# A change to a kernel

A Trainium2 kernel in raw Bass. Each change is traced through the code before it is run; then its result is given, and at the end why.

## The inputs

From the reference program:

~~~python
kernel_name = 'mk_dlrm_tower_d1_rec_r8_62ba59'
~~~

The reference program's inputs, by name, type and shape:

~~~text
dense_ctx: float32 [512, 16]
ids: int32 [512, 32]
tbl_0: float32 [1250, 16]
tbl_1: float32 [125000, 16]
tbl_2: float32 [125000, 16]
tbl_3: float32 [1000, 16]
tbl_4: float32 [1000, 16]
tbl_5: float32 [12500, 16]
tbl_6: float32 [12500, 16]
tbl_7: float32 [1250, 16]
tbl_8: float32 [12500, 16]
tbl_9: float32 [12500, 16]
tbl_10: float32 [12500, 16]
tbl_11: float32 [12500, 16]
tbl_12: float32 [12500, 16]
tbl_13: float32 [125000, 16]
tbl_14: float32 [12500, 16]
tbl_15: float32 [1250, 16]
tbl_16: float32 [125000, 16]
tbl_17: float32 [12500, 16]
tbl_18: float32 [1250, 16]
tbl_19: float32 [1250, 16]
tbl_20: float32 [1000, 16]
tbl_21: float32 [125000, 16]
tbl_22: float32 [125000, 16]
tbl_23: float32 [12500, 16]
tbl_24: float32 [1000, 16]
tbl_25: float32 [1250, 16]
tbl_26: float32 [1000, 16]
tbl_27: float32 [12500, 16]
tbl_28: float32 [1250, 16]
tbl_29: float32 [1000, 16]
tbl_30: float32 [1250, 16]
tbl_31: float32 [12500, 16]
W_top1: float32 [208, 512]
b_top1: float32 [512]
W_top2: float32 [512, 256]
b_top2: float32 [256]
W_top3: float32 [256, 1]
L0_rec_W0: float32 [32, 32, 64]
L0_rec_W1: float32 [32, 64, 64]
L0_rec_W2: float32 [32, 64, 64]
~~~

## The kernel

This version passes the check below.

~~~python
from contextlib import ExitStack
import numpy as np
import concourse.bass as bass
from concourse import mybir
F32 = mybir.dt.float32
BF16 = mybir.dt.bfloat16
I32 = mybir.dt.int32
ALU = mybir.AluOpType
ACT = mybir.ActivationFunctionType
AX_X = mybir.AxisListType.X
B, M, D, H = 512, 32, 16, 64
P = 128
NT = B // P
CH = 512
DC = CH // P
PAIR = 2 * CH
NPAIR = D * P // PAIR
OUT1, OUT2, NCTX = 512, 256, 16
T1 = 5
T2 = M * H // P
PARTS = 3
POOL_TILES = ((3, 6, 8, 10, 12, 14), (1, 3, 5, 7, 9, 11, 13, 14))
POOL_SLOTS = max(len(x) for x in POOL_TILES)
DVE_SLOTS = 5
BC_SLOTS = 3
GATHERS_FIRST = 20
TURN_AFTER = 9
def fill_order():
    order = []
    for j in range(2):
        order += [("bc", j, t) for t in range(T2)]
        order += [("rep", j + 1, 0)] + [("shift", j + 1, t) for t in range(T1)]
    return order + [("none", 2, 0)] * (-len(order) % BC_SLOTS)
FILLS = fill_order()
REAL_FILLS = [x for x in FILLS if x[0] != "none"]
FIRST_FILLS = 1 + T1
COPIES = [x for x in FILLS if x[0] in ("bc", "rep")]
DVE_TILES = [[t for t in range(T2) if t not in POOL_TILES[j]] for j in range(2)]
DVE_PRODUCTS = [(layer, j, t) for j in range(2) for layer, ts in (("L2", range(T2)), ("L3", DVE_TILES[j]))
                for t in ts]
POOL_PRODUCTS = [(j, t) for j in range(2) for t in POOL_TILES[j]]
assert len(DVE_PRODUCTS) % DVE_SLOTS == 0
assert all(T2 - 1 in DVE_TILES[j] for j in range(2))
def interaction_tower(nc, ids, tables, sel, ident, w0a, w0b, w1, w2, ctx_t,
                      wt1, bt1, wt2, bt2, wt3, out):
    with ExitStack() as ctx:
        def sb(name, shape, dt=F32):
            return ctx.enter_context(nc.sbuf_tensor(name, shape, dt))
        def sem(name):
            return ctx.enter_context(nc.semaphore(name))
        idx = sb("idx", [P, M], I32)
        emb = sb("emb", [P, M, D])
        sel_sb = sb("sel_sb", [PARTS * M, sel.shape[1]], BF16)
        id_sb = sb("id_sb", [P, P])
        x_hi = sb("x_hi", [P, CH], BF16)
        x_mid = sb("x_mid", [P, CH], BF16)
        x_lo = sb("x_lo", [P, CH], BF16)
        x_rest = sb("x_rest", [P, CH])
        xp = sb("xp", [PARTS * M, 2, PAIR], BF16)
        x_rep = sb("x_rep", [P, PAIR])
        x_bc = sb("x_bc", [P, T2, PAIR])
        xk1 = sb("xk1", [P, PAIR])
        xk2 = sb("xk2", [P, PAIR])
        z1 = sb("z1", [P, T1, PAIR])
        z = sb("z", [P, DVE_SLOTS, PAIR])
        zp = sb("zp", [P, POOL_SLOTS, PAIR])
        relu = sb("relu", [P, 2, CH])
        sums = sb("sums", [P, 2, 3, B])
        w0_sb = sb("w0_sb", [P, T1, H])
        w0b_sb = sb("w0b_sb", [P, T1 - 1, H])
        w1_sb = sb("w1_sb", [P, T2, H])
        w2_sb = sb("w2_sb", [P, T2, H])
        wt1a_sb = sb("wt1a_sb", [P, OUT1])
        wt1b_sb = sb("wt1b_sb", [H + NCTX, OUT1])
        wt2_sb = sb("wt2_sb", [P, OUT1 // P, OUT2])
        wt3_sb = sb("wt3_sb", [P, OUT2 // P])
        bt1_sb = sb("bt1_sb", [P, OUT1 // P])
        bt2_sb = sb("bt2_sb", [P, OUT2 // P])
        h_a = sb("h_a", [P, B])
        h_b = sb("h_b", [H + NCTX, B])
        h1 = x_bc[:, 0:2, :].rearrange("p a (c b) -> p (a c) b", b=B)
        h2 = x_bc[:, 2, :].rearrange("p (c b) -> p c b", b=B)
        upper = x_bc[0:H, 3:5, :].rearrange("p a (c b) -> p (a c) b", b=B)[:, 0:3, :]
        y_sb = x_bc[0:1, 5, 0:B]
        acc = ctx.enter_context(nc.psum_tensor("acc", [P, 2, CH], F32))
        bc = ctx.enter_context(nc.psum_tensor("bc", [P, BC_SLOTS, PAIR], F32))
        s_idx = sem("idx_loaded")
        s_go = sem("gathers_may_start")
        s_gathered = sem("rows_gathered")
        s_const = sem("x_constants_loaded")
        s_w = sem("layer_weights_loaded")
        s_wt = sem("tower_weights_loaded")
        s_w0 = sem("w0_folded")
        s_turned = sem("rows_turned")
        s_hi = sem("hi_split")
        s_rest = sem("rest_left")
        s_mid = sem("mid_split")
        s_lo = sem("lo_split")
        s_xp = [sem(f"parts_in_place_{j}") for j in range(2)]
        s_fill = sem("psum_filled")
        s_copy = sem("replica_copied")
        s_z1 = sem("layer1_products")
        s_z = sem("products_by_vector")
        s_zp = sem("products_by_gpsimd")
        s_used = sem("vector_products_used")
        s_layer1 = sem("layer1_accumulated")
        s_xk = {n: sem(f"xk{n}_ready") for n in (1, 2)}
        s_relu = {n: sem(f"relu{n}_ready") for n in (1, 2, 3)}
        s_sum = sem("dims_summed")
        s_fold = sem("pairs_folded")
        s_upper = sem("upper_moved")
        s_h = sem("tower_input_ready")
        s_m1 = sem("tower1_accumulated")
        s_h1 = sem("tower1_ready")
        s_m2 = sem("tower2_accumulated")
        s_h2 = sem("tower2_ready")
        s_m3 = sem("tower3_accumulated")
        s_y = sem("y_ready")
        s_out = sem("out_written")
        block = ctx.enter_context(nc.Block())
        def filled(r, kind, j, t=0):
            return FIRST_FILLS + r * len(REAL_FILLS) + REAL_FILLS.index((kind, j, t)) + 1
        def copied(r, kind, j, t=0):
            return 1 + r * len(COPIES) + COPIES.index((kind, j, t)) + 1
        def product(r, layer, j, t):
            return r * len(DVE_PRODUCTS) + DVE_PRODUCTS.index((layer, j, t)) + 1
        def pool_product(r, j, t):
            return r * len(POOL_PRODUCTS) + POOL_PRODUCTS.index((j, t)) + 1
        def product1(r, j, t):
            return T1 * (2 * r + j) + t + 1
        def parts(r, j):
            return 16 * 2 * PARTS * (r + 1 + j // 2)
        def used(r, layer, j, t):
            return DVE_SLOTS + product(r, layer, j, t)
        def pair(r, j):
            return 2 * r + j + 1
        def fill_slot(kind, j, t=0):
            return FILLS.index((kind, j, t)) % BC_SLOTS
        def product_slot(layer, j, t):
            return DVE_PRODUCTS.index((layer, j, t)) % DVE_SLOTS
        def rows_of(t):
            return P if t < T1 - 1 else M
        @block.sync
        def _(sp):
            def load_indices(tile):
                sp.dma_start(idx[:], ids.rearrange("(t p) f -> t p f", p=P)[tile]).then_inc(s_idx, 16)
            def place_parts(j):
                for n, part in enumerate((x_hi, x_mid, x_lo)):
                    for c in range(2):
                        q = (2 * j + c) * M
                        sp.dma_start(xp[n * M:(n + 1) * M, j, c * CH:(c + 1) * CH],
                                     part[q:q + M, :]).then_inc(s_xp[j], 16)
            load_indices(0)
            sp.dma_start(sel_sb[:], sel).then_inc(s_const, 16)
            sp.dma_start(id_sb[:], ident).then_inc(s_const, 16)
            sp.dma_start(w0_sb[:, 0:T1 - 1, :], w0a[:, 0:T1 - 1, :]).then_inc(s_w, 16)
            sp.dma_start(w0_sb[0:M, T1 - 1, :], w0a[0:M, T1 - 1, :]).then_inc(s_w, 16)
            sp.dma_start(w0b_sb[:], w0b).then_inc(s_w, 16)
            sp.dma_start(w1_sb[:], w1.rearrange("m h k -> (m h) k").rearrange("(t p) k -> p t k", p=P)
                         ).then_inc(s_w, 16)
            sp.dma_start(w2_sb[:], w2.rearrange("m h k -> (m h) k").rearrange("(t p) k -> p t k", p=P)
                         ).then_inc(s_w, 16)
            sp.dma_start(wt1a_sb[:], wt1[0:P, :]).then_inc(s_wt, 16)
            sp.dma_start(wt1b_sb[:], wt1[P:P + H + NCTX, :]).then_inc(s_wt, 16)
            sp.dma_start(wt2_sb[:], wt2.rearrange("(t p) n -> p t n", p=P)).then_inc(s_wt, 16)
            sp.dma_start(wt3_sb[:], wt3).then_inc(s_wt, 16)
            sp.dma_start(bt1_sb[:], bt1).then_inc(s_wt, 16)
            sp.dma_start(bt2_sb[:], bt2).then_inc(s_wt, 16)
            sp.dma_start(h_b[H:H + NCTX, :], ctx_t).then_inc(s_wt, 16)
            sp.wait_ge(s_gathered, 16 * M)
            load_indices(1)
            sp.wait_ge(s_lo, 1)
            place_parts(0)
            place_parts(1)
            def next_tile(r, load):
                sp.wait_ge(s_gathered, 16 * M * (r + 2))
                if load:
                    load_indices(r + 2)
                sp.wait_ge(s_lo, r + 2)
                sp.wait_ge(s_fill, filled(r, "bc", 0, T2 - 1))
                place_parts(0)
                sp.wait_ge(s_fill, filled(r, "bc", 1, T2 - 1))
                place_parts(1)
            with sp.Fori(0, NT - 2) as r:
                next_tile(r, True)
            next_tile(NT - 2, False)
            sp.wait_ge(s_y, 1)
            sp.dma_start(out.rearrange("b n -> n b"), y_sb).then_inc(s_out, 16)
            sp.wait_ge(s_out, 16)
        @block.gpsimd
        def _(pool):
            def gather(first, last):
                for f in range(first, last):
                    nc.gpsimd.indirect_dma_start(
                        emb[:, f, :], None, tables[f],
                        bass.IndirectOffsetOnAxis(idx[:, f:f + 1], axis=0)).then_inc(s_gathered, 16)
            def multiply(r, j):
                pool.wait_ge(s_xk[2], 4 * pair(r, j))
                for n, t in enumerate(POOL_TILES[j]):
                    pool.wait_ge(s_copy, copied(r, "bc", j, t))
                    nc.gpsimd.tensor_tensor(zp[:, n, :], x_bc[:, t, :], xk2[:], ALU.mult).then_inc(s_zp, 1)
            pool.wait_ge(s_idx, 16)
            gather(0, M)
            with pool.Fori(0, NT - 1) as r:
                pool.wait_ge(s_turned, r + 1)
                pool.wait_ge(s_idx, 16 * (r + 2))
                nc.gpsimd.sem_inc(s_go, 1)
                gather(0, GATHERS_FIRST)
                multiply(r, 0)
                gather(GATHERS_FIRST, M)
                multiply(r, 1)
            multiply(NT - 1, 0)
            multiply(NT - 1, 1)
        @block.scalar
        def _(act):
            def copy_bc(r, j, t):
                act.wait_ge(s_z, product(r, "L2", j, t))
                nc.scalar.activation(x_bc[:, t, :], bc[:, fill_slot("bc", j, t), :], ACT.Copy).then_inc(s_copy, 1)
            def copy_rep(r, j):
                act.wait_ge(s_fill, filled(r, "rep", j))
                nc.scalar.activation(x_rep[:], bc[:, fill_slot("rep", j), :], ACT.Copy).then_inc(s_copy, 1)
            def split_hi(n):
                act.wait_ge(s_turned, n)
                nc.scalar.activation(x_hi[:], acc[:, 0, :], ACT.Copy).then_inc(s_hi, 1)
            def split_mid(n):
                act.wait_ge(s_rest, n)
                nc.scalar.activation(x_mid[:], x_rest[:], ACT.Copy).then_inc(s_mid, 1)
            def evacuate(layer, at):
                if layer < 3:
                    xk = (xk1, xk2)[layer - 1]
                    for c in range(2):
                        for half in range(2):
                            nc.scalar.activation(xk[half * H:(half + 1) * H, c * CH:(c + 1) * CH],
                                                 acc[c * H:(c + 1) * H, at, :], ACT.Relu).then_inc(s_xk[layer], 1)
                nc.scalar.activation(relu[:, at, :], acc[:, at, :], ACT.Relu).then_inc(s_relu[layer], 1)
            def pass_(r, j, more, turn):
                for t in range(T2):
                    copy_bc(r, j, t)
                    if turn and t == TURN_AFTER:
                        split_hi(r + 2)
                    if turn and t == TURN_AFTER + 2:
                        split_mid(r + 2)
                if more:
                    copy_rep(r, j + 1)
                act.wait_ge(s_used, used(r, "L2", j, T2 - 1))
                evacuate(2, j)
                if more:
                    act.wait_ge(s_layer1, pair(r, j + 1))
                    evacuate(1, 1 - j)
                act.wait_ge(s_used, used(r, "L3", j, T2 - 1))
                evacuate(3, j)
            split_hi(1)
            split_mid(1)
            copy_rep(-1, 2)
            act.wait_ge(s_layer1, 1)
            evacuate(1, 0)
            with act.Fori(0, NT - 1) as r:
                pass_(r, 0, True, False)
                pass_(r, 1, True, True)
            pass_(NT - 1, 0, True, False)
            pass_(NT - 1, 1, False, False)
            act.wait_ge(s_fold, 1)
            nc.scalar.activation(upper, sums[H:P, 0, :, :], ACT.Copy).then_inc(s_upper, 1)
            act.wait_ge(s_wt, 16 * 7)
            for n in range(OUT1 // P):
                act.wait_ge(s_m1, n + 1)
                nc.scalar.activation(h1[:, n, :], bc[:, n // 2, (n % 2) * B:(n % 2 + 1) * B], ACT.Relu,
                                     bias=bt1_sb[:, n:n + 1]).then_inc(s_h1, 1)
            for n in range(OUT2 // P):
                act.wait_ge(s_m2, n + 1)
                nc.scalar.activation(h2[:, n, :], bc[:, 2, n * B:(n + 1) * B], ACT.Relu,
                                     bias=bt2_sb[:, n:n + 1]).then_inc(s_h2, 1)
            act.wait_ge(s_m3, 1)
            nc.scalar.activation(y_sb, acc[0:1, 0, :], ACT.Copy).then_inc(s_y, 1)
        @block.vector
        def _(dve):
            def subtract_hi(n):
                dve.wait_ge(s_hi, n)
                nc.vector.tensor_tensor(x_rest[:], acc[:, 0, :], x_hi[:], ALU.subtract).then_inc(s_rest, 1)
            def split_lo(n):
                dve.wait_ge(s_mid, n)
                nc.vector.tensor_tensor(x_lo[:], x_rest[:], x_mid[:], ALU.subtract).then_inc(s_lo, 1)
            def sum_dims(layer, n, j, tile):
                dve.wait_ge(s_relu[layer], n)
                nc.vector.tensor_reduce(sums[:, j, layer - 1, bass.ts(tile, P)],
                                        relu[:, j, :].rearrange("p (d b) -> p b d", b=P),
                                        AX_X, ALU.add).then_inc(s_sum, 1)
            def multiply1(t, n_fill, slot):
                rows = rows_of(t)
                dve.wait_ge(s_fill, n_fill)
                nc.vector.tensor_tensor(z1[0:rows, t, :], bc[0:rows, slot, :], x_rep[0:rows, :],
                                        ALU.mult).then_inc(s_z1, 1)
            def multiply(r, layer, j, t):
                dve.wait_ge(s_used, product(r, layer, j, t))
                out_z = z[:, product_slot(layer, j, t), :]
                if layer == "L2":
                    dve.wait_ge(s_fill, filled(r, "bc", j, t))
                    nc.vector.tensor_tensor(out_z, bc[:, fill_slot("bc", j, t), :], xk1[:],
                                            ALU.mult).then_inc(s_z, 1)
                else:
                    dve.wait_ge(s_copy, copied(r, "bc", j, t))
                    nc.vector.tensor_tensor(out_z, x_bc[:, t, :], xk2[:], ALU.mult).then_inc(s_z, 1)
            def pass_(r, j, before, more, turn):
                dve.wait_ge(s_xk[1], 4 * pair(r, j))
                for t in range(T2):
                    multiply(r, "L2", j, t)
                    if before and t == 4:
                        sum_dims(3, pair(r, j) - 1, 1 - j, r if j == 1 else r - 1)
                    if turn and t == TURN_AFTER:
                        subtract_hi(r + 2)
                    if turn and t == TURN_AFTER + 2:
                        split_lo(r + 2)
                if more:
                    dve.wait_ge(s_copy, copied(r, "rep", j + 1))
                    for t in range(T1):
                        multiply1(t, filled(r, "shift", j + 1, t), fill_slot("shift", j + 1, t))
                dve.wait_ge(s_xk[2], 4 * pair(r, j))
                for n, t in enumerate(DVE_TILES[j]):
                    multiply(r, "L3", j, t)
                    if n == 1:
                        sum_dims(2, pair(r, j), j, r)
                    if more and n == 4:
                        sum_dims(1, pair(r, j + 1), 1 - j, r if j == 0 else r + 1)
            dve.wait_ge(s_w, 16 * 5)
            for q, rows, t in ((M, M, 0), (2 * M, 2 * M, 0), (0, M, 1)):
                w, wb = w0_sb[q:q + rows, t:T1 - 1, :], w0b_sb[q:q + rows, t:, :]
                nc.vector.tensor_tensor(w, w, wb, ALU.add).then_inc(s_w0, 1)
            subtract_hi(1)
            split_lo(1)
            dve.wait_ge(s_copy, 1)
            for t in range(T1):
                multiply1(t, filled(-1, "shift", 2, t), fill_slot("shift", 2, t))
            sum_dims(1, 1, 0, 0)
            with dve.Fori(0, NT - 1) as r:
                pass_(r, 0, False, True, False)
                pass_(r, 1, True, True, True)
                sum_dims(3, pair(r, 1), 1, r)
            pass_(NT - 1, 0, False, True, False)
            pass_(NT - 1, 1, True, False, False)
            sum_dims(3, pair(NT - 1, 1), 1, NT - 1)
            dve.wait_ge(s_sum, 6 * NT)
            nc.vector.tensor_tensor(sums[:, 0, :, :], sums[:, 0, :, :], sums[:, 1, :, :],
                                    ALU.add).then_inc(s_fold, 1)
            dve.wait_ge(s_fold, 1)
            dve.wait_ge(s_upper, 1)
            for n, dst in enumerate((h_a[0:H, :], h_a[H:P, :], h_b[0:H, :])):
                nc.vector.tensor_tensor(dst, sums[0:H, 0, n, :], upper[:, n, :], ALU.add).then_inc(s_h, 1)
        @block.tensor
        def _(pe):
            def turn(tile):
                pe.wait_ge(s_gathered, 16 * M * (tile + 1))
                for d in range(D):
                    c, dd = d // DC, d % DC
                    mm = nc.tensor.matmul(acc[c * M:(c + 1) * M, 0, dd * P:(dd + 1) * P], emb[:, :, d],
                                          id_sb[:], start=True, stop=True)
                mm.then_inc(s_turned, 1)
            def replicate(slot, kind, j, t):
                n = {"rep": 0, "shift": 1 + t, "bc": 1 + T1 + t}[kind]
                for c in range(2):
                    mm = nc.tensor.matmul(bc[:, slot, c * CH:(c + 1) * CH], sel_sb[:, n * P:(n + 1) * P],
                                          xp[:, j % 2, c * CH:(c + 1) * CH], start=True, stop=True)
                mm.then_inc(s_fill, 1)
            def fill(r, n):
                if FILLS[n % len(FILLS)][0] == "none":
                    return
                kind, j, t = FILLS[n - BC_SLOTS]
                if kind in ("bc", "rep"):
                    pe.wait_ge(s_copy, copied(r, kind, j, t))
                if kind == "shift":
                    pe.wait_ge(s_z1, product1(r, j, t))
                kind, j, t = FILLS[n % len(FILLS)]
                if kind == "rep":
                    pe.wait_ge(s_xp[j % 2], parts(r, j))
                replicate(n % BC_SLOTS, kind, j, t)
            def fill_after(r, kind, j, t, more):
                n = FILLS.index((kind, j, t)) + BC_SLOTS
                if more or n < FILLS.index(("rep", 2, 0)):
                    fill(r, n)
            def accumulate(zt, w, t, n, at, rows=P):
                for c in range(2):
                    mm = nc.tensor.matmul(acc[c * H:(c + 1) * H, at, :], w[0:rows, t, :],
                                          zt[0:rows, c * CH:(c + 1) * CH], start=(t == 0), stop=(t == n - 1))
                return mm
            def layer1(r, j, more):
                fill_after(r, "rep", j, 0, more)
                for t in range(T1):
                    pe.wait_ge(s_z1, product1(r, j, t))
                    mm = accumulate(z1[:, t, :], w0_sb, t, T1, j % 2, rows_of(t))
                    if t == T1 - 1:
                        mm.then_inc(s_layer1, 1)
                    fill_after(r, "shift", j, t, more)
                if j == 2:
                    for n, (kind, _, _) in enumerate(FILLS):
                        if kind == "none":
                            fill(r, n + BC_SLOTS)
            def pass_(r, j, more, with_turn):
                pe.wait_ge(s_relu[1], pair(r, j))
                for t in range(T2):
                    pe.wait_ge(s_z, product(r, "L2", j, t))
                    accumulate(z[:, product_slot("L2", j, t), :], w1_sb, t, T2, j).then_inc(s_used, 1)
                    fill_after(r, "bc", j, t, more)
                    if with_turn and t == TURN_AFTER:
                        pe.wait_ge(s_relu[3], pair(r, 0))
                        turn(r + 1)
                if j == 0:
                    layer1(r, 1, more)
                elif more:
                    pe.wait_ge(s_rest, r + 2)
                    layer1(r, 2, more)
                pe.wait_ge(s_relu[2], pair(r, j))
                for t in range(T2):
                    if t in POOL_TILES[j]:
                        pe.wait_ge(s_zp, pool_product(r, j, t))
                        accumulate(zp[:, POOL_TILES[j].index(t), :], w2_sb, t, T2, j)
                    else:
                        pe.wait_ge(s_z, product(r, "L3", j, t))
                        accumulate(z[:, product_slot("L3", j, t), :], w2_sb, t, T2, j).then_inc(s_used, 1)
            pe.wait_ge(s_const, 16 * 2)
            turn(0)
            pe.wait_ge(s_xp[0], parts(-1, 2))
            for n, (kind, j, t) in enumerate(FILLS):
                if (kind, j) == ("rep", 2) or (kind, j) == ("shift", 2) and t < BC_SLOTS - 1:
                    mm = replicate(n % BC_SLOTS, kind, j, t)
            pe.wait_ge(s_w, 16 * 5)
            pe.wait_ge(s_w0, 3)
            nc.tensor.sem_inc(s_used, DVE_SLOTS)
            layer1(-1, 2, True)
            with pe.Fori(0, NT - 1) as r:
                pass_(r, 0, True, False)
                pass_(r, 1, True, True)
            pass_(NT - 1, 0, False, False)
            pass_(NT - 1, 1, False, False)
            pe.wait_ge(s_wt, 16 * 7)
            pe.wait_ge(s_h, 3)
            for n in range(OUT1 // P):
                dst = bc[:, n // 2, (n % 2) * B:(n % 2 + 1) * B]
                nc.tensor.matmul(dst, wt1a_sb[:, n * P:(n + 1) * P], h_a[:], start=True, stop=False)
                nc.tensor.matmul(dst, wt1b_sb[:, n * P:(n + 1) * P], h_b[:], start=False,
                                 stop=True).then_inc(s_m1, 1)
            for n in range(OUT2 // P):
                for c in range(OUT1 // P):
                    pe.wait_ge(s_h1, c + 1)
                    mm = nc.tensor.matmul(bc[:, 2, n * B:(n + 1) * B], wt2_sb[:, c, n * P:(n + 1) * P],
                                          h1[:, c, :], start=(c == 0), stop=(c == OUT1 // P - 1))
                mm.then_inc(s_m2, 1)
            for c in range(OUT2 // P):
                pe.wait_ge(s_h2, c + 1)
                mm = nc.tensor.matmul(acc[0:1, 0, :], wt3_sb[:, c:c + 1], h2[:, c, :],
                                      start=(c == 0), stop=(c == OUT2 // P - 1))
            mm.then_inc(s_m3, 1)
def selections():
    q = np.arange(P)
    rows = [q % M]
    rows += [(q % M + 4 * t + q // M) % M for t in range(T1)]
    rows += [2 * t + q // H for t in range(T2)]
    return np.concatenate([(np.arange(PARTS * M)[:, None] % M == r[None, :]) for r in rows], axis=1)
def kernel(**inputs):
    import ml_dtypes
    import concourse.bacc as bacc
    from concourse.bass_utils import run_bass_kernel_spmd
    nc = bacc.Bacc("TRN2", target_bir_lowering=False, num_devices=1)
    arrays = {}
    def give(name, a):
        a = np.ascontiguousarray(a)
        arrays[name] = a
        return nc.dram_tensor(name, a.shape, mybir.dt.from_np(a.dtype), kind="ExternalInput").ap()
    w0 = np.asarray(inputs["L0_rec_W0"])
    m = np.arange(M)
    shift = np.arange(M // 2 + 1)[:, None]
    direct = w0[m[None, :], (m[None, :] + shift) % M]
    mirror = w0[(m[None, :] + shift) % M, m[None, :]]
    tiled = [a[:16].reshape(4, P, H).transpose(1, 0, 2) for a in (direct, mirror)]
    last = direct[M // 2, np.arange(P) % M][:, None, :]
    args = [
        give("ids_dram", inputs["ids"]),
        [give(f"tbl_{f}_dram", inputs[f"tbl_{f}"]) for f in range(M)],
        give("sel_dram", selections().astype(ml_dtypes.bfloat16)),
        give("ident_dram", np.eye(P, dtype=np.float32)),
        give("w0a_dram", np.concatenate([tiled[0], last], axis=1)),
        give("w0b_dram", tiled[1]),
        give("w1_dram", inputs["L0_rec_W1"]),
        give("w2_dram", inputs["L0_rec_W2"]),
        give("ctx_dram", np.asarray(inputs["dense_ctx"]).T),
        give("wt1_dram", inputs["W_top1"]),
        give("bt1_dram", np.asarray(inputs["b_top1"]).reshape(OUT1 // P, P).T),
        give("wt2_dram", inputs["W_top2"]),
        give("bt2_dram", np.asarray(inputs["b_top2"]).reshape(OUT2 // P, P).T),
        give("wt3_dram", np.asarray(inputs["W_top3"]).reshape(OUT2 // P, P).T),
    ]
    out = nc.dram_tensor("out_dram", (B, 1), F32, kind="ExternalOutput").ap()
    interaction_tower(nc, *args, out)
    return run_bass_kernel_spmd(nc, [arrays], core_ids=[0]).results[0]["out_dram"]
~~~

## The check

Each version is built for the chip and then run in the instruction-level simulator with its race detector on. The run must end, and the outputs must be finite and agree with the reference within bounds. A version can fail by a data race, a semaphore race, a deadlock, NaN or inf, wrong values, a read of memory that it has not written, or a refusal by the build. The simulator fills memory that was never written with NaN and refuses most reads of bytes that still belong to an earlier tile. The race detector takes semaphore waits and drains, with what follows from them, as order. Queue order serves between TensorE's matmuls and transposes, except in the row-tile case below; on another engine it does not order a compute instruction's write after an earlier compute instruction's read, whatever the distance. It also counts as data races, when nothing orders them, two engines on one PSUM bank and 32-partition quadrant, reads included; two matmuls from different row tiles of one tiling mode into one bank and quadrant; and two Pool instructions in which different Q7 cores both read or both write the same 16 partitions, the cores being counted from each operand's start partition. A wait on an engine's compute instruction covers its earlier compute instructions. Most reads of SBUF or PSUM bytes last written under another tensor's name are refused, padding included.

## Change 1, to the kernel above

~~~diff
--- before.py
+++ after.py
@@ -19,30 +19,35 @@
 T1 = 5
 T2 = M * H // P
 PARTS = 3
-POOL_TILES = ((3, 6, 8, 10, 12, 14), (1, 3, 5, 7, 9, 11, 13, 14))
-POOL_SLOTS = max(len(x) for x in POOL_TILES)
-DVE_SLOTS = 5
+DMA_TILES = (6, 7, 8, 9, 10, 11, 12, 13, 14, 15)
+KEPT_TILES = tuple(t for t in range(T2) if t not in DMA_TILES)
+ORDER2 = (0, 1, 6, 2, 7, 8, 3, 9, 10, 4, 11, 12, 5, 13, 14, 15)
+ORDER3 = DMA_TILES + KEPT_TILES
+POOL_TILES = {("L2", 0): (8, 10, 13), ("L3", 0): (8, 11, 14, 0, 3),
+              ("L2", 1): (8, 10, 13), ("L3", 1): (8, 11, 14, 0, 3)}
+DVE_SLOTS = 6
+POOL_SLOTS = 4
 BC_SLOTS = 3
-GATHERS_FIRST = 20
-TURN_AFTER = 9
+GATHERS_FIRST = 16
+TURN_AT = 9
 def fill_order():
     order = []
     for j in range(2):
-        order += [("bc", j, t) for t in range(T2)]
+        order += [("bc", j, t) for t in ORDER2 if t in KEPT_TILES]
         order += [("rep", j + 1, 0)] + [("shift", j + 1, t) for t in range(T1)]
     return order + [("none", 2, 0)] * (-len(order) % BC_SLOTS)
 FILLS = fill_order()
 REAL_FILLS = [x for x in FILLS if x[0] != "none"]
 FIRST_FILLS = 1 + T1
 COPIES = [x for x in FILLS if x[0] in ("bc", "rep")]
-DVE_TILES = [[t for t in range(T2) if t not in POOL_TILES[j]] for j in range(2)]
-DVE_PRODUCTS = [(layer, j, t) for j in range(2) for layer, ts in (("L2", range(T2)), ("L3", DVE_TILES[j]))
-                for t in ts]
-POOL_PRODUCTS = [(j, t) for j in range(2) for t in POOL_TILES[j]]
-assert len(DVE_PRODUCTS) % DVE_SLOTS == 0
-assert all(T2 - 1 in DVE_TILES[j] for j in range(2))
+PRODUCTS = [(layer, j, t) for j in range(2) for layer, order in (("L2", ORDER2), ("L3", ORDER3)) for t in order]
+DVE_PRODUCTS = [x for x in PRODUCTS if x[2] not in POOL_TILES[x[:2]]]
+POOL_PRODUCTS = [x for x in PRODUCTS if x[2] in POOL_TILES[x[:2]]]
+assert len(DVE_PRODUCTS) % DVE_SLOTS == 0 and len(POOL_PRODUCTS) % POOL_SLOTS == 0
+assert all(("L2", j, ORDER2[-1]) in DVE_PRODUCTS and ("L3", j, ORDER3[-1]) in DVE_PRODUCTS for j in range(2))
+assert all(x in DVE_PRODUCTS for x in PRODUCTS if x[0] == "L2" and x[2] in KEPT_TILES)
 def interaction_tower(nc, ids, tables, sel, ident, w0a, w0b, w1, w2, ctx_t,
-                      wt1, bt1, wt2, bt2, wt3, out):
+                      wt1, bt1, wt2, bt2, wt3, x_dram, out):
     with ExitStack() as ctx:
         def sb(name, shape, dt=F32):
             return ctx.enter_context(nc.sbuf_tensor(name, shape, dt))
@@ -58,6 +63,7 @@
         x_rest = sb("x_rest", [P, CH])
         xp = sb("xp", [PARTS * M, 2, PAIR], BF16)
         x_rep = sb("x_rep", [P, PAIR])
+        x_all = sb("x_all", [P, CH])
         x_bc = sb("x_bc", [P, T2, PAIR])
         xk1 = sb("xk1", [P, PAIR])
         xk2 = sb("xk2", [P, PAIR])
@@ -99,10 +105,14 @@
         s_xp = [sem(f"parts_in_place_{j}") for j in range(2)]
         s_fill = sem("psum_filled")
         s_copy = sem("replica_copied")
+        s_all = sem("x_all_ready")
+        s_dram = sem("x_in_dram")
+        s_xd = {t: sem(f"replica_{t}_loaded") for t in DMA_TILES}
         s_z1 = sem("layer1_products")
         s_z = sem("products_by_vector")
         s_zp = sem("products_by_gpsimd")
         s_used = sem("vector_products_used")
+        s_zp_used = sem("gpsimd_products_used")
         s_layer1 = sem("layer1_accumulated")
         s_xk = {n: sem(f"xk{n}_ready") for n in (1, 2)}
         s_relu = {n: sem(f"relu{n}_ready") for n in (1, 2, 3)}
@@ -124,8 +134,8 @@
             return 1 + r * len(COPIES) + COPIES.index((kind, j, t)) + 1
         def product(r, layer, j, t):
             return r * len(DVE_PRODUCTS) + DVE_PRODUCTS.index((layer, j, t)) + 1
-        def pool_product(r, j, t):
-            return r * len(POOL_PRODUCTS) + POOL_PRODUCTS.index((j, t)) + 1
+        def pool_product(r, layer, j, t):
+            return r * len(POOL_PRODUCTS) + POOL_PRODUCTS.index((layer, j, t)) + 1
         def product1(r, j, t):
             return T1 * (2 * r + j) + t + 1
         def parts(r, j):
@@ -138,15 +148,22 @@
             return FILLS.index((kind, j, t)) % BC_SLOTS
         def product_slot(layer, j, t):
             return DVE_PRODUCTS.index((layer, j, t)) % DVE_SLOTS
+        def pool_slot(layer, j, t):
+            return POOL_PRODUCTS.index((layer, j, t)) % POOL_SLOTS
+        def wait_replica(eng, r, layer, j, t):
+            if t in DMA_TILES:
+                eng.wait_ge(s_xd[t], 16 * 2 * pair(r, j))
+            else:
+                eng.wait_ge(s_copy, copied(r, "bc", j, t))
         def rows_of(t):
             return P if t < T1 - 1 else M
         @block.sync
         def _(sp):
             def load_indices(tile):
                 sp.dma_start(idx[:], ids.rearrange("(t p) f -> t p f", p=P)[tile]).then_inc(s_idx, 16)
-            def place_parts(j):
-                for n, part in enumerate((x_hi, x_mid, x_lo)):
-                    for c in range(2):
+            def place_parts(j, chunks=(0, 1)):
+                for c in chunks:
+                    for n, part in enumerate((x_hi, x_mid, x_lo)):
                         q = (2 * j + c) * M
                         sp.dma_start(xp[n * M:(n + 1) * M, j, c * CH:(c + 1) * CH],
                                      part[q:q + M, :]).then_inc(s_xp[j], 16)
@@ -167,23 +184,53 @@
             sp.dma_start(bt1_sb[:], bt1).then_inc(s_wt, 16)
             sp.dma_start(bt2_sb[:], bt2).then_inc(s_wt, 16)
             sp.dma_start(h_b[H:H + NCTX, :], ctx_t).then_inc(s_wt, 16)
+            def store_x(tile):
+                sp.wait_ge(s_all, tile + 1)
+                for c in range(2 * PAIR // CH):
+                    sp.dma_start(x_dram[tile, :, c * CH:(c + 1) * CH], x_all[c * M:(c + 1) * M, :]
+                                 ).then_inc(s_dram, 16)
+            def load_replicas(tile, j, t):
+                for q in range(2):
+                    row = x_dram[tile, 2 * t + q:2 * t + q + 1, j * PAIR:(j + 1) * PAIR]
+                    sp.dma_start(x_bc[q * H:(q + 1) * H, t, :], row.to_broadcast([H, PAIR])
+                                 ).then_inc(s_xd[t], 16)
+            def next_replicas(r, j, tile):
+                for t in DMA_TILES:
+                    if ("L3", j, t) in DVE_PRODUCTS:
+                        sp.wait_ge(s_z, product(r, "L3", j, t))
+                    else:
+                        sp.wait_ge(s_zp, pool_product(r, "L3", j, t))
+                    load_replicas(tile, 1 - j, t)
             sp.wait_ge(s_gathered, 16 * M)
             load_indices(1)
             sp.wait_ge(s_lo, 1)
             place_parts(0)
+            store_x(0)
+            sp.wait_ge(s_dram, 16 * 4)
+            for t in DMA_TILES:
+                load_replicas(0, 0, t)
             place_parts(1)
-            def next_tile(r, load):
-                sp.wait_ge(s_gathered, 16 * M * (r + 2))
+            def round_(r, load, more):
+                if more:
+                    sp.wait_ge(s_gathered, 16 * M * (r + 2))
                 if load:
                     load_indices(r + 2)
+                next_replicas(r, 0, r)
+                if not more:
+                    return
                 sp.wait_ge(s_lo, r + 2)
-                sp.wait_ge(s_fill, filled(r, "bc", 0, T2 - 1))
+                sp.wait_ge(s_fill, filled(r, "bc", 0, KEPT_TILES[-1]))
                 place_parts(0)
-                sp.wait_ge(s_fill, filled(r, "bc", 1, T2 - 1))
-                place_parts(1)
+                store_x(r + 1)
+                sp.wait_ge(s_fill, filled(r, "bc", 1, KEPT_TILES[-1]))
+                place_parts(1, (0,))
+                sp.wait_ge(s_dram, 16 * 4 * (r + 2))
+                place_parts(1, (1,))
+                next_replicas(r, 1, r + 1)
             with sp.Fori(0, NT - 2) as r:
-                next_tile(r, True)
-            next_tile(NT - 2, False)
+                round_(r, True, True)
+            round_(NT - 2, False, True)
+            round_(NT - 1, False, False)
             sp.wait_ge(s_y, 1)
             sp.dma_start(out.rearrange("b n -> n b"), y_sb).then_inc(s_out, 16)
             sp.wait_ge(s_out, 16)
@@ -194,23 +241,35 @@
                     nc.gpsimd.indirect_dma_start(
                         emb[:, f, :], None, tables[f],
                         bass.IndirectOffsetOnAxis(idx[:, f:f + 1], axis=0)).then_inc(s_gathered, 16)
-            def multiply(r, j):
-                pool.wait_ge(s_xk[2], 4 * pair(r, j))
-                for n, t in enumerate(POOL_TILES[j]):
-                    pool.wait_ge(s_copy, copied(r, "bc", j, t))
-                    nc.gpsimd.tensor_tensor(zp[:, n, :], x_bc[:, t, :], xk2[:], ALU.mult).then_inc(s_zp, 1)
+            def multiply(r, layer, j):
+                xk, s_ready = (xk1, s_xk[1]) if layer == "L2" else (xk2, s_xk[2])
+                pool.wait_ge(s_ready, 4 * pair(r, j))
+                for which, _, t in [x for x in POOL_PRODUCTS if x[:2] == (layer, j)]:
+                    wait_replica(pool, r, layer, j, t)
+                    pool.wait_ge(s_zp_used, pool_product(r, layer, j, t))
+                    nc.gpsimd.tensor_tensor(zp[:, pool_slot(layer, j, t), :], x_bc[:, t, :], xk[:],
+                                            ALU.mult).then_inc(s_zp, 1)
+            def start_gather(tile):
+                pool.wait_ge(s_turned, tile)
+                pool.wait_ge(s_idx, 16 * (tile + 1))
+                nc.gpsimd.sem_inc(s_go, 1)
+                gather(0, GATHERS_FIRST)
+            def round_(r, rest, more):
+                multiply(r, "L2", 0)
+                if rest:
+                    gather(GATHERS_FIRST, M)
+                multiply(r, "L3", 0)
+                multiply(r, "L2", 1)
+                if more:
+                    start_gather(r + 2)
+                multiply(r, "L3", 1)
             pool.wait_ge(s_idx, 16)
             gather(0, M)
-            with pool.Fori(0, NT - 1) as r:
-                pool.wait_ge(s_turned, r + 1)
-                pool.wait_ge(s_idx, 16 * (r + 2))
-                nc.gpsimd.sem_inc(s_go, 1)
-                gather(0, GATHERS_FIRST)
-                multiply(r, 0)
-                gather(GATHERS_FIRST, M)
-                multiply(r, 1)
-            multiply(NT - 1, 0)
-            multiply(NT - 1, 1)
+            start_gather(1)
+            with pool.Fori(0, NT - 2) as r:
+                round_(r, True, True)
+            round_(NT - 2, True, False)
+            round_(NT - 1, False, False)
         @block.scalar
         def _(act):
             def copy_bc(r, j, t):
@@ -222,6 +281,9 @@
             def split_hi(n):
                 act.wait_ge(s_turned, n)
                 nc.scalar.activation(x_hi[:], acc[:, 0, :], ACT.Copy).then_inc(s_hi, 1)
+            def keep_x(n):
+                act.wait_ge(s_rest, n)
+                nc.scalar.activation(x_all[:], acc[:, 0, :], ACT.Copy).then_inc(s_all, 1)
             def split_mid(n):
                 act.wait_ge(s_rest, n)
                 nc.scalar.activation(x_mid[:], x_rest[:], ACT.Copy).then_inc(s_mid, 1)
@@ -234,23 +296,27 @@
                                                  acc[c * H:(c + 1) * H, at, :], ACT.Relu).then_inc(s_xk[layer], 1)
                 nc.scalar.activation(relu[:, at, :], acc[:, at, :], ACT.Relu).then_inc(s_relu[layer], 1)
             def pass_(r, j, more, turn):
-                for t in range(T2):
-                    copy_bc(r, j, t)
-                    if turn and t == TURN_AFTER:
+                for n, t in enumerate(ORDER2):
+                    if t in KEPT_TILES:
+                        copy_bc(r, j, t)
+                    if turn and n == TURN_AT:
                         split_hi(r + 2)
-                    if turn and t == TURN_AFTER + 2:
+                    if turn and n == TURN_AT + 2:
                         split_mid(r + 2)
+                        act.wait_ge(s_dram, 16 * 4 * (r + 1))
+                        keep_x(r + 2)
                 if more:
                     copy_rep(r, j + 1)
-                act.wait_ge(s_used, used(r, "L2", j, T2 - 1))
+                act.wait_ge(s_used, used(r, "L2", j, ORDER2[-1]))
                 evacuate(2, j)
                 if more:
                     act.wait_ge(s_layer1, pair(r, j + 1))
                     evacuate(1, 1 - j)
-                act.wait_ge(s_used, used(r, "L3", j, T2 - 1))
+                act.wait_ge(s_used, used(r, "L3", j, ORDER3[-1]))
                 evacuate(3, j)
             split_hi(1)
             split_mid(1)
+            keep_x(1)
             copy_rep(-1, 2)
             act.wait_ge(s_layer1, 1)
             evacuate(1, 0)
@@ -293,30 +359,32 @@
             def multiply(r, layer, j, t):
                 dve.wait_ge(s_used, product(r, layer, j, t))
                 out_z = z[:, product_slot(layer, j, t), :]
-                if layer == "L2":
+                if layer == "L2" and t in KEPT_TILES:
                     dve.wait_ge(s_fill, filled(r, "bc", j, t))
-                    nc.vector.tensor_tensor(out_z, bc[:, fill_slot("bc", j, t), :], xk1[:],
-                                            ALU.mult).then_inc(s_z, 1)
+                    x = bc[:, fill_slot("bc", j, t), :]
                 else:
-                    dve.wait_ge(s_copy, copied(r, "bc", j, t))
-                    nc.vector.tensor_tensor(out_z, x_bc[:, t, :], xk2[:], ALU.mult).then_inc(s_z, 1)
+                    wait_replica(dve, r, layer, j, t)
+                    x = x_bc[:, t, :]
+                nc.vector.tensor_tensor(out_z, x, (xk1 if layer == "L2" else xk2)[:], ALU.mult).then_inc(s_z, 1)
             def pass_(r, j, before, more, turn):
                 dve.wait_ge(s_xk[1], 4 * pair(r, j))
-                for t in range(T2):
-                    multiply(r, "L2", j, t)
-                    if before and t == 4:
+                for n, t in enumerate(ORDER2):
+                    if ("L2", j, t) in DVE_PRODUCTS:
+                        multiply(r, "L2", j, t)
+                    if before and n == 4:
                         sum_dims(3, pair(r, j) - 1, 1 - j, r if j == 1 else r - 1)
-                    if turn and t == TURN_AFTER:
+                    if turn and n == TURN_AT:
                         subtract_hi(r + 2)
-                    if turn and t == TURN_AFTER + 2:
+                    if turn and n == TURN_AT + 2:
                         split_lo(r + 2)
                 if more:
                     dve.wait_ge(s_copy, copied(r, "rep", j + 1))
                     for t in range(T1):
                         multiply1(t, filled(r, "shift", j + 1, t), fill_slot("shift", j + 1, t))
                 dve.wait_ge(s_xk[2], 4 * pair(r, j))
-                for n, t in enumerate(DVE_TILES[j]):
-                    multiply(r, "L3", j, t)
+                for n, t in enumerate(ORDER3):
+                    if ("L3", j, t) in DVE_PRODUCTS:
+                        multiply(r, "L3", j, t)
                     if n == 1:
                         sum_dims(2, pair(r, j), j, r)
                     if more and n == 4:
@@ -349,8 +417,8 @@
         def _(pe):
             def turn(tile):
                 pe.wait_ge(s_gathered, 16 * M * (tile + 1))
-                for d in range(D):
-                    c, dd = d // DC, d % DC
+                for dd, c in np.ndindex(DC, D // DC):
+                    d = c * DC + dd
                     mm = nc.tensor.matmul(acc[c * M:(c + 1) * M, 0, dd * P:(dd + 1) * P], emb[:, :, d],
                                           id_sb[:], start=True, stop=True)
                 mm.then_inc(s_turned, 1)
@@ -376,16 +444,26 @@
                 n = FILLS.index((kind, j, t)) + BC_SLOTS
                 if more or n < FILLS.index(("rep", 2, 0)):
                     fill(r, n)
-            def accumulate(zt, w, t, n, at, rows=P):
+            def accumulate(zt, w, at, first, last):
                 for c in range(2):
-                    mm = nc.tensor.matmul(acc[c * H:(c + 1) * H, at, :], w[0:rows, t, :],
-                                          zt[0:rows, c * CH:(c + 1) * CH], start=(t == 0), stop=(t == n - 1))
+                    mm = nc.tensor.matmul(acc[c * H:(c + 1) * H, at, :], w, zt[:, c * CH:(c + 1) * CH],
+                                          start=first, stop=last)
                 return mm
+            def layer23(r, layer, j, t, n):
+                w = (w1_sb if layer == "L2" else w2_sb)[:, t, :]
+                if (layer, j, t) in DVE_PRODUCTS:
+                    pe.wait_ge(s_z, product(r, layer, j, t))
+                    zt, s_done = z[:, product_slot(layer, j, t), :], s_used
+                else:
+                    pe.wait_ge(s_zp, pool_product(r, layer, j, t))
+                    zt, s_done = zp[:, pool_slot(layer, j, t), :], s_zp_used
+                accumulate(zt, w, j, n == 0, n == T2 - 1).then_inc(s_done, 1)
             def layer1(r, j, more):
                 fill_after(r, "rep", j, 0, more)
                 for t in range(T1):
                     pe.wait_ge(s_z1, product1(r, j, t))
-                    mm = accumulate(z1[:, t, :], w0_sb, t, T1, j % 2, rows_of(t))
+                    rows = rows_of(t)
+                    mm = accumulate(z1[0:rows, t, :], w0_sb[0:rows, t, :], j % 2, t == 0, t == T1 - 1)
                     if t == T1 - 1:
                         mm.then_inc(s_layer1, 1)
                     fill_after(r, "shift", j, t, more)
@@ -395,26 +473,21 @@
                             fill(r, n + BC_SLOTS)
             def pass_(r, j, more, with_turn):
                 pe.wait_ge(s_relu[1], pair(r, j))
-                for t in range(T2):
-                    pe.wait_ge(s_z, product(r, "L2", j, t))
-                    accumulate(z[:, product_slot("L2", j, t), :], w1_sb, t, T2, j).then_inc(s_used, 1)
-                    fill_after(r, "bc", j, t, more)
-                    if with_turn and t == TURN_AFTER:
+                for n, t in enumerate(ORDER2):
+                    layer23(r, "L2", j, t, n)
+                    if t in KEPT_TILES:
+                        fill_after(r, "bc", j, t, more)
+                    if with_turn and n == TURN_AT:
                         pe.wait_ge(s_relu[3], pair(r, 0))
                         turn(r + 1)
                 if j == 0:
                     layer1(r, 1, more)
                 elif more:
-                    pe.wait_ge(s_rest, r + 2)
+                    pe.wait_ge(s_all, r + 2)
                     layer1(r, 2, more)
                 pe.wait_ge(s_relu[2], pair(r, j))
-                for t in range(T2):
-                    if t in POOL_TILES[j]:
-                        pe.wait_ge(s_zp, pool_product(r, j, t))
-                        accumulate(zp[:, POOL_TILES[j].index(t), :], w2_sb, t, T2, j)
-                    else:
-                        pe.wait_ge(s_z, product(r, "L3", j, t))
-                        accumulate(z[:, product_slot("L3", j, t), :], w2_sb, t, T2, j).then_inc(s_used, 1)
+                for n, t in enumerate(ORDER3):
+                    layer23(r, "L3", j, t, n)
             pe.wait_ge(s_const, 16 * 2)
             turn(0)
             pe.wait_ge(s_xp[0], parts(-1, 2))
@@ -424,6 +497,7 @@
             pe.wait_ge(s_w, 16 * 5)
             pe.wait_ge(s_w0, 3)
             nc.tensor.sem_inc(s_used, DVE_SLOTS)
+            nc.tensor.sem_inc(s_zp_used, POOL_SLOTS)
             layer1(-1, 2, True)
             with pe.Fori(0, NT - 1) as r:
                 pass_(r, 0, True, False)
@@ -488,5 +562,6 @@
         give("wt3_dram", np.asarray(inputs["W_top3"]).reshape(OUT2 // P, P).T),
     ]
     out = nc.dram_tensor("out_dram", (B, 1), F32, kind="ExternalOutput").ap()
-    interaction_tower(nc, *args, out)
+    x_dram = nc.dram_tensor("x_dram", (NT, M, 2 * PAIR), F32).ap()
+    interaction_tower(nc, *args, x_dram, out)
     return run_bass_kernel_spmd(nc, [arrays], core_ids=[0]).results[0]["out_dram"]
~~~

### Trace

1. The diff, hunk by hunk.
- Constants: `DMA_TILES` 6..15, `KEPT_TILES` 0..5, `ORDER2`, `ORDER3`, a new `POOL_TILES`, 6 DVE slots, 4 Pool slots, `TURN_AT = 9`. `fill_order` keeps only kept tiles.
- New SBUF tensor `x_all`; new argument `x_dram`.
- Semaphores `s_all`, `s_dram`, ten `s_xd`, `s_zp_used`.
- Helpers `pool_product`, `pool_slot`, `wait_replica`; `place_parts` gets chunks.
- SP: `store_x`, `load_replicas`, `next_replicas`, `round_`.
- Pool: L2 products too, split gathers, `start_gather`.
- ACT: `keep_x`, copies only of kept tiles. DVE: L2 reads `x_bc` for DMA tiles.
- PE: `turn` order, `layer23`, `s_all` wait, `sem_inc(s_zp_used, POOL_SLOTS)`.
- Host: `x_dram` of (4, 32, 2048) F32.

2. Counts. DVE products per j: L2 16-3 = 13, L3 16-5 = 11, so 48 in all, and 48 % 6 = 0. Pool products: 8 per j, 16 in all, 16 % 4 = 0. FILLS: bc0 at 0..5, rep1 at 6, shift1 at 7..11, bc1 at 12..17, rep2 at 18, shift2 at 19..23. That is 24, with no "none" entry, and 24 % 3 = 0. Slots repeat each round. SBUF: z plus zp falls from 13 to 10 slots of 4096 bytes while `x_all` adds 2048, so the total shrinks.

3. Are the DRAM replicas the right rows? `turn` puts d = c*4+dd at partitions c*32.., columns dd*128... `store_x` puts chunk c at columns c*512.., giving column d*128+b. `load_replicas` puts row 2t+q in partitions q*64.., as the selection `2 * t + q // H` does. The values agree.

4. Are `x_dram` and `x_all` ordered? Tile 0 is stored, then SP waits `s_dram` >= 64 before loading. In round r, SP waits 64*(r+2) before reading tile r+1. `keep_x(r+2)` waits `s_dram` >= 64*(r+1), so the old stores have read `x_all`. Each wait needs the full count of every DMA in the group; the next group starts only after `s_all`, which ACT raises after its own wait. This is the full-count rule that the Trainium skill gives under DMA: Bandwidth & Descriptors.

5. Can a replica be overwritten while still read? For t=10, Pool reads it in L2 and DVE in L3; SP waits only for the L3 product. DVE's L3 follows `s_xk[2]`, which follows ACT's wait on the last L2 use, and PE waited `s_zp` for 10 and 13 before that use. For t=11 and 14, Pool's L3 waits the same `s_xk[2]`, hence after DVE's L2. For t=8 both are Pool's, with SP waiting on the later one. No overlap.

6. acc bank 0. `keep_x(n)` waits `s_rest` >= n, so DVE's read is over. PE waits `s_all` >= r+2 before `layer1(r, 2)`. At the start, PE's first `layer1` matmul waits `s_z1` >= 1; DVE's product there waits `s_copy` >= 1, and `copy_rep` stands after `keep_x(1)` on ACT. A wait on `copy_rep` covers it.

7. Prologue fills. rep2, shift 0 and shift 1 go to slots 0, 1, 2. `layer1(-1, 2)` then fills 21, 22, 23 and bc0 tiles 0, 1, 2 (n = 24, 25, 26). The rep wait is copied(-1, "rep", 2) = 1 - 14 + 13 + 1 = 1, which is met. These proceed.

8. Pass (0, 0). The fills after bc0 tile 3 give n = 6, rep1, needing `s_xp[1]` >= parts(0,1) = 96. SP issues `place_parts(1)` in its prologue without needing anything from this pass, so the wait is met. The gathers: Pool does L2 0, the rest of tile 1, L3 0. SP waits `s_gathered` >= 1024, then loads indices and the j=1 replicas as L3 products complete. No cycle here.

9. Pass (0, 1): where does PE ask for the next tile's parts relative to `turn(1)`? PE walks `ORDER2`: n=0 tile 0, n=1 tile 1, n=3 tile 2, n=6 tile 3, n=9 tile 4, n=12 tile 5. After a kept tile it calls `fill_after(r, "bc", j, t, more)`, whose index is `FILLS.index((kind, j, t)) + BC_SLOTS`.
- n=0: 12+3 = 15, bc1 tile 3.
- n=1: 16, bc1 tile 4.
- n=3: 17, bc1 tile 5.
- n=6: 15+3 = 18, which is ("rep", 2, 0).
In `fill`, the copied wait for (bc, 1, 3) is met by ACT. Then `if kind == "rep": pe.wait_ge(s_xp[j % 2], parts(r, j))` asks `s_xp[0]` >= 16*2*3*(0+1+1) = 192.

10. Who raises `s_xp[0]` to 192? Only `place_parts(0)` does, 6 DMAs of 16 each. The prologue call gives 96. The next stands in SP's `round_` behind `sp.wait_ge(s_lo, r + 2)`, that is 2. `split_lo(2)` waits `s_mid` >= 2, `split_mid(2)` waits `s_rest` >= 2, `subtract_hi(2)` waits `s_hi` >= 2, and `split_hi(2)` waits `s_turned` >= 2. That increment comes from `turn(1)`, which PE issues under `if with_turn and n == TURN_AT`, at n=9, behind the n=6 wait on PE's own stream.

11. Could the wait be met otherwise, or skipped? `more` is True in `pass_(r, 1, True, True)`, so `fill` is called. The prologue raises `s_turned` only to 1. No other engine touches `s_xp[0]`. In the old order rep2 was index 38, filled after index 35 = (bc, 1, 13), later than t=9, so the turn came first. Shortening the fill list moved the request to n=6 while the turn stayed at 9. The cycle is PE -> `s_xp[0]` -> SP -> `s_lo` -> DVE/ACT splits -> `s_turned` -> PE.

12. Remaining places. Pool's `start_gather(2)` waits `s_turned` >= 2 and is stuck as well. `s_zp_used` starts at 4 and lets product k run once k-4 is used, matching four slots. Overwriting kept `x_bc` tiles follows ACT's wait on the last L3 use, which covers Pool's tiles 0 and 3. The new Pool operands are all in SBUF, so they are legal.

13. Weighing. Replica loads, the DRAM round trip, bank 0 and the slot counts all close. The one fault is certain on every schedule in the first round: PE waits at n=6 of pass (0, 1) for parts that depend on its own turn at n=9. Nothing earlier is seen to race or be refused. The forecast is a deadlock.

Verdict before the run: it deadlocks (chance of passing: 3 in 100).

### Result

The version deadlocked.

~~~text
DeadlockException: Deadlock detected!
simulate(): machine quiescent with 12 timeline(s) still parked — deadlock:
  Core 0: SP waits for DVE, DVE waits for ACT, ACT waits for PE, PE waits for SP.
  The program has branches, so an instruction said to be still to come may never run.
  Core 0: SP is stuck at I-2813 (FusedRegOps, just before kernel.py:168): lo_split (Sem111) is 1 and must be >= 2. DVE I-1583 (TensorTensor, kernel.py:348) would add 1, but comes 7 instructions after I-1571, where DVE is stuck.
  Core 0: DVE is stuck at I-1571 (TensorTensor, kernel.py:345): hi_split (Sem108) is 1 and must be >= 2. ACT I-1173 (Activation, kernel.py:283) would add 1, but ACT is stuck at it.
  Core 0: ACT is stuck at I-1173 (Activation, kernel.py:283): rows_turned (Sem107) is 1 and must be >= 2. PE I-2319 (Matmult, kernel.py:422) would add 1, but comes 30 instructions after I-2278, where PE is stuck.
  Core 0: PE is stuck at I-2278 (Matmult, kernel.py:428): pa
~~~

## Trying a fix

Steps 9 to 11 found it: PE at I-2278 is likely the `s_xp[0]` wait (its line is cut), 30 instructions before the increment `rows_turned` needs; ACT, DVE and SP wait behind it. The turn must precede n=6; 5 is the latest place that does.

~~~diff
--- before.py
+++ after.py
@@ -30,5 +30,5 @@
 BC_SLOTS = 3
 GATHERS_FIRST = 16
-TURN_AT = 9
+TURN_AT = 5
 def fill_order():
     order = []
~~~

The turn now precedes the rep fill. The splits end at n=7, where DVE needs only the use of the product at n=0 and replica 9, which SP loads before its `s_lo` wait; the kept tiles involved are already filled. Bank 0 stays guarded by `s_relu[3]` and `s_all`, and no count or space changes. What remains is a later race that the deadlock hid; none was found in the recount. Chance of passing: 88 in 100.

The patched version passed the check.

The run confirms that a turn at n=5 breaks the ring, and no hidden fault showed; the patched version was not run on a chip. "The turn must precede n=6" is too strong: the rep fill could instead be issued after the turn. The try guessed at the cut line; its printed start `pa`, the words "PE waits for SP" and steps 9 to 11 support the guess. The patch cures the fault.

## Why change 1 failed

The deciding rule is in the code: a wait must not stand ahead of the instruction on its own in-order stream that its increment depends on. Before the change the turn stood at t=9 and the rep fill after t=13, so that order held. A chip would hang too (not run), since no schedule supplies the missing 96.

The trace in hindsight. The forecast was right. Steps 9 to 11 decided it, and their indices, counts and turn position hold on recounting. The message confirms the four-engine ring and that the earlier fills and pass (0, 0) get through. It leaves the later rounds unrun; the patched version keeps the replica loads and the DRAM round trip unchanged, and `keep_x` keeps its waits and only moves with `TURN_AT` (from n=11 to n=7), so the simulator accepts what steps 3 to 6 argued.

To carry over. When a look-ahead fill list is shortened or reordered, recompute at which loop position each fill's wait is now issued, and check that every instruction of the same engine on which that wait's increment depends stands ahead of the wait.
